# A change to a kernel

A Trainium2 kernel in raw Bass. Each change is traced through the code before it is run; then its result is given, and at the end why.

## The inputs

From the reference program:

~~~python
kernel_name = 'mk_seq_preln_d1_jaxref_r8_23dd58'
~~~

The reference program's inputs, by name, type and shape:

~~~text
L0_attn_hidden: float32 [8, 512, 128]
L0_attn_w_norm_in: float32 [128]
L0_attn_w_in_proj: float32 [128, 1544]
L0_attn_conv_w: float32 [256, 1, 4]
L0_attn_conv_b: float32 [256]
L0_attn_w_dt: float32 [8, 256]
L0_attn_b_dt: float32 [256]
L0_attn_A_log: float32 [8]
L0_attn_D: float32 [8]
L0_attn_w_norm_out: float32 [256]
L0_attn_w_out_proj: float32 [256, 128]
L0_ffn_gate_w: float32 [128, 4]
L0_ffn_gate_b: float32 [4]
L0_ffn_sw1: float32 [2, 128, 512]
L0_ffn_sb1: float32 [2, 512]
L0_ffn_sw2: float32 [2, 512, 128]
L0_ffn_sb2: float32 [2, 128]
L0_ffn_rw1: float32 [4, 128, 512]
L0_ffn_rb1: float32 [4, 512]
L0_ffn_rw2: float32 [4, 512, 128]
L0_ffn_rb2: float32 [4, 128]
~~~

## The kernel

This version passes the check below. Parts that the changes do not touch are left out, as marked.

~~~python
from contextlib import ExitStack
import numpy as np
import concourse.bass as bass
from concourse import mybir
ALU = mybir.AluOpType
ACT = mybir.ActivationFunctionType
AX_X = mybir.AxisListType.X
F32 = mybir.dt.float32
F32R = mybir.dt.float32r
BF16 = mybir.dt.bfloat16
P = 128
NCH = 4
SEQ = NCH * P
DI = 256
NB = DI // P
NH = 8
NP = NH // 2
HD = DI // NH
NS = 64
NG = 6
NE = 4
NF = 4
# ... lines 23 to 26 left out
CHUNKS_FROM = 12
LATE = 4
LN_EPS = 1e-5
RMS_EPS = float(np.finfo(np.float32).eps)
CLAMP = 30.0
Z0, DT0, X0, B0, C0, WCOLS = 0, 256, 512, 768, 1280, 1792
def nth(s, per, k):
    if isinstance(s, int) and s * per + k <= 0:
        return None
    return s * per + k
def is_seq(s, n):
    return isinstance(s, int) and s == n
def build(nc, a, out):
    n_seq = a["hidden"].shape[0]
    x_dram = a["hidden"].rearrange("s (c p) d -> s p c d", p=P)
    out_dram = out.rearrange("s (c p) d -> s p c d", p=P)
    with ExitStack() as ctx:
        def sb(name, shape, dt=F32):
            return ctx.enter_context(nc.sbuf_tensor(name, shape, dt))
        def sem(name):
            return ctx.enter_context(nc.semaphore(name))
        bank = [ctx.enter_context(nc.psum_tensor(f"bank{i}", [P, 512], F32)) for i in range(8)]
        HID = bank[0:2]
        FOUT = bank[2]
        TR = bank[3]
        MAIN = bank[4:8]
        TR_BF = TR[:, 0:256].bitcast(BF16)
        B2_BF = MAIN[2][:, 0:256].bitcast(BF16)
        ident = sb("ident", [P, P])
        ident_bf = sb("ident_bf", [P, P], BF16)
        ones = sb("ones", [P, P])
# ... lines 58 to 60 left out
        pick_head = sb("pick_head", [3 * NH, NH, P], BF16)
# ... lines 62 to 66 left out
        CT = sb("CT", [P, NP, SEQ])
        w_raw = CT[:].rearrange("p n t -> p (n t)")[:, 0:1544]
        wh = sb("wh", [P, WCOLS], F32R)
        wl = sb("wl", [P, WCOLS], F32R)
# ... lines 71 to 80 left out
        conv_w = sb("conv_w", [P, NB, TAPS])
        w_dt = sb("w_dt", [NH, DI])
        wdtT = sb("wdtT", [NH, P])
        b_dt = sb("b_dt", [P, DI])
# ... lines 85 to 91 stand in the diff
        gw_sum = sb("gw_sum", [P, NE])
        gw_f = sb("gw_f", [P, NE])
# ... lines 94 to 115 left out
        hTh = sb("hTh", [P, SEQ], F32R)
        hTl = sb("hTl", [P, SEQ], F32R)
# ... lines 118 to 129 stand in the diff
        rem2 = sb("rem2", [P, NCH, NH])
        lparts = sb("lparts", [P, NCH, 3, NH], BF16)
        lT = sb("lT", [3 * NH, SEQ], BF16)
        btok = sb("btok", [P, NP * P])
# ... lines 134 to 146 stand in the diff
        x1 = late_part(NCH * P).rearrange("p (c d) -> p c d", c=NCH)
        st2 = sb("st2", [P, NCH, 6])
# ... lines 149 to 153 left out
        fTh = sb("fTh", [P, SEQ], F32R)
        fTl = sb("fTl", [P, SEQ], F32R)
# ... lines 156 to 176 left out
        rows_in, win_in, wdt_in, wf_in, small_in = (sem(n) for n in ("rows_in", "win_in", "wdt_in", "wf_in", "small_in"))
# ... lines 178 to 190 left out
        hTl_ready = sem("hTl_ready")
        xr_scales = sem("xr_scales")
        xr_ready = sem("xr_ready")
        proj_psum = sem("proj_psum")
        xpad_ready = sem("xpad_ready")
        sz_ready = sem("sz_ready")
        dtv_ready = sem("dtv_ready")
        b_ready = sem("b_ready")
# ... lines 199 to 204 stand in the diff
        dt_exp = sem("dt_exp")
# ... lines 206 to 212 stand in the diff
        seg_psum = sem("seg_psum")
# ... lines 214 to 216 left out
        btok_ready = sem("btok_ready")
# ... lines 218 to 232 stand in the diff
        x1_ready = sem("x1_ready")
# ... lines 234 to 274 left out
        def at(k):
            return slice(k * P, (k + 1) * P)
        @block.sync
        def _(sp_eng):
# ... lines 279 to 281 left out
            sp_eng.dma_start(x_in[:], x_dram[0]).then_inc(x_loaded, 16)
            sp_eng.dma_start(w_raw, a["w_in_proj"]).then_inc(win_in, 16)
            r = 0
            for v in src:
                sp_eng.dma_start(rows[r:r + v.shape[0], :], v).then_inc(rows_in, 16)
                r += v.shape[0]
# ... lines 288 to 294 stand in the diff
            sp_eng.dma_start(w_out_raw[:], a["w_out_proj"].rearrange("(b p) o -> p b o", p=P)).then_inc(small_in, 16)
            sp_eng.dma_start(wf_raw[:, 0, 0:2, :], a["sw1"].rearrange("n d f -> d n f")).then_inc(wf_in, 16)
            sp_eng.dma_start(wf_raw[:, 0, 2:6, :], a["rw1"].rearrange("n d f -> d n f")).then_inc(wf_in, 16)
            sp_eng.dma_start(wf_raw[:, 1, 0:2, :].rearrange("p n (b o) -> p n b o", o=P),
                             a["sw2"].rearrange("n (b p) o -> p n b o", p=P)).then_inc(wf_in, 16)
            sp_eng.dma_start(wf_raw[:, 1, 2:6, :].rearrange("p n (b o) -> p n b o", o=P),
                             a["rw2"].rearrange("n (b p) o -> p n b o", p=P)).then_inc(wf_in, 16)
            def body(s, prev, older):
                if s is not None and not is_seq(s, n_seq - 1):
                    sp_eng.wait_ge(xr_ready, nth(s, 4, 4))
                    sp_eng.dma_start(x_in[:], x_dram[s + 1]).then_inc(x_loaded, 16)
                if older is not None:
                    sp_eng.wait_ge(out_ready, nth(older, 1, 1))
                    sp_eng.dma_start(out_dram[older], out_t).then_inc(out_stored, 16)
            bodies(sp_eng, body)
            sp_eng.wait_ge(out_stored, 16 * n_seq)
        @block.tensor
        def _(pe):
            mm = nc.tensor.matmul
            def split(dst, stat_h, stat_l, mov_h, mov_l):
                mm(dst, stat_h, mov_l, start=True, stop=False)
# ... lines 316 to 323 stand in the diff
                ins.then_inc(hnT_psum, 1)
            def proj(s, j):
                dst = MAIN[j % 4 if j > 1 else 1 - j]
# ... lines 327 to 351 stand in the diff
                ins.then_inc(proj_psum, 1)
# ... lines 353 to 362 stand in the diff
                    pe.wait_ge(out_ready, nth(older, 1, 1))
                elif prev is not None:
                    pe.wait_ge(gate_logits, nth(prev, 2, 2))
                if is_seq(s, 0):
                    pe.wait_ge(tables_set, 10)
                pe.wait_ge(dt_steps, nth(s, 3, 3))
# ... lines 369 to 375 stand in the diff
                ins.then_inc(lT_psum, 1)
            def segments(s, c):
                for hf in range(2):
                    dst = MAIN[hf]
                    if c == 0 and hf == 0:
                        pe.wait_ge(lT_ready, nth(s, 1, 1))
# ... lines 382 to 388 stand in the diff
                        ins = mm(dst[:, at(n)], pick_head[:, 2 * n + hf, :], lT[:, at(c)], start=True, stop=True)
                    ins.then_inc(seg_psum, 1)
            def b_tokens(s, c):
# ... lines 392 to 399 stand in the diff
            def gram(s, c, prev):
                if c == 0:
                    pe.wait_ge(c2_ready, nth(s, 3, 3))
                    if prev is not None:
                        pe.wait_ge(wbc_ready, nth(prev, 4, 4))
                else:
                    pe.wait_ge(mg_ready, nth(s, 8, 2 * c))
                for n in range(NP):
                    for hf in range(2):
                        q = slice(NS * hf, NS * hf + NS)
# ... lines 410 to 421 stand in the diff
                    for n in range(NP):
# ... lines 423 to 455 stand in the diff
                ins.then_inc(fT_psum, 1)
            def gate(prev):
                pe.wait_ge(fTl_ready, nth(prev, 1, 1))
                for c in range(NCH):
                    ins = split(TR[:, c * NE:(c + 1) * NE], fTh[:, at(c)], fTl[:, at(c)], gwh[:], gwl[:])
                ins.then_inc(gate_psum, 1)
            def g_transposes(s, prev):
# ... lines 463 to 465 left out
                for c in range(NCH):
                    ins = nc.tensor.transpose(B2_BF[0:3 * NE, at(c)], gparts[:, c, :, :].rearrange("p a h -> p (a h)"), ident_bf[:])
# ... lines 468 to 476 left out
            def first(prev, b):
# ... lines 478 to 485 left out
            def second(prev, b):
# ... lines 487 to 498 left out
                mm(FOUT[:], w2h[:, g, k, :], act_l[:, r, :], start=begins, stop=False)
                mm(FOUT[:], w2l[:, g, k, :], act_h[:, r, :], start=False, stop=False)
# ... lines 501 to 507 stand in the diff
                    pe.wait_ge(wf_in, 4 * 16)
# ... lines 509 to 511 left out
                dst = HID[g % 2]
                mm(dst[:], neg_ones[:], wf_raw[:, 0, g, :], start=True, stop=False)
                for k in range(NF):
                    b = g * NF + k
                    ins = mm(dst[:, at(k)], b1[:, b:b + 1].to_broadcast([P, P]), ident[:], start=False, stop=k == NF - 1)
                ins.then_inc(fold_psum, 1)
            def out_transposes(prev, older):
# ... lines 519 to 523 left out
                for c in range(NCH):
                    ins = nc.tensor.transpose(TR[:, at(c)], acc[:, at(c)], ident[:])
                ins.then_inc(outT_psum, 1)
            def scan_part(s, prev, older, i):
# ... lines 528 to 551 left out
                if i >= CHUNKS_FROM:
                    c, step = divmod(i - CHUNKS_FROM, 3)
                    if step == 0:
                        segments(s, c)
# ... lines 556 to 564 stand in the diff
                        y_product(s, c)
            def body(s, prev, older):
# ... lines 567 to 595 left out
                if s is not None:
# ... lines 597 to 605 stand in the diff
            nc.tensor.transpose(MAIN[0][:, 0:35], rows[:], ident[0:35, 0:35]).then_inc(cols_psum, 1)
            hn_transposes(0)
            pe.wait_ge(w_scaled, 1)
            nc.tensor.transpose(MAIN[1][0:NH, 0:P], w_raw[:, 1536:1544], ident[:]).then_inc(wdtT_psum, 1)
            pe.wait_ge(wdtT_set, 1)
            pe.wait_ge(wdt_in, 16)
            mm(MAIN[2][:, 0:DI], wdtT[:], w_dt[:], start=True, stop=True).then_inc(wdt_psum, 1)
            bodies(pe, body)
        @block.scalar
        def _(act):
# ... lines 616 to 620 left out
            def w1_high(g):
                act.wait_ge(fold_set, g + 1)
                nc.scalar.copy(w1h[:, g, :], wf_raw[:, 0, g, :]).then_inc(fh_set, 1)
            def hT(s):
                act.wait_ge(hnT_psum, nth(s, 1, 1))
                nc.scalar.copy(hTh[:], TR[:]).then_inc(hTh_ready, 1)
            def x_copy(s, b):
                act.wait_ge(proj_psum, nth(s, 14, b + 1))
                nc.scalar.copy(xpad[:, b, TAPS - 1:], MAIN[1 - b][:]).then_inc(xpad_ready, 1)
# ... lines 630 to 648 stand in the diff
                act.wait_ge(dt_exp, nth(s, 1, 1))
                nc.scalar.activation(sp[:], sp[:], ACT.Ln, bias=1.0).then_inc(dt_log, 1)
            def gate_exps(prev):
                act.wait_ge(gate_logits, nth(prev, 2, 2))
# ... lines 653 to 664 stand in the diff
            def relu(prev, b):
# ... lines 666 to 669 left out
            def keep_x1(prev, older):
# ... lines 671 to 673 left out
                nc.scalar.copy(x1_kept[:], x1).then_inc(x1_kept_ready, 1)
            def shared_out(prev):
                act.wait_ge(second_done, nth(prev, NBLK, 8))
                if (v := nth(prev, 1, 0)) is not None:
                    act.wait_ge(outT_psum, v)
# ... lines 679 to 685 stand in the diff
                        act.wait_ge(mg_ready, v)
                    if c > 0 and hf == 0:
                        act.wait_ge(xw_ready, nth(s, 6, 2 * c))
                    for n in range(NP):
                        ins = nc.scalar.activation(decay[:, hf, n, :], MAIN[hf][:, at(n)], ACT.Exp, bias=lneg[:, c, 2 * n + hf:2 * n + hf + 1])
                    ins.then_inc(decay_ready, 1)
# ... lines 692 to 718 stand in the diff
                    if is_seq(s, 0):
                        w2_high()
                    chunk_decays(s)
                if i >= CHUNKS_FROM:
# ... lines 723 to 730 stand in the diff
                for i in range(NBLK):
# ... lines 732 to 749 left out
                        softplus(s)
# ... lines 751 to 757 stand in the diff
            act.wait_ge(wdtT_psum, 1)
            nc.scalar.copy(wdtT[:], MAIN[1][0:NH, 0:P]).then_inc(wdtT_set, 1)
            act.wait_ge(cols_set, 1)
            nc.scalar.activation(b2sh[:], b2s[:, 0:1], ACT.Identity, bias=b2s[:, 1:2]).then_inc(b2_set, 1)
# ... lines 762 to 768 stand in the diff
        def _(dve):
            v_ = nc.vector
            def split_small():
                dve.wait_ge(a_set, 1)
                v_.tensor_scalar(a_neg[:], a_exp[:], -1.0 / HD, None, ALU.mult).then_inc(a_set, 1)
                dve.wait_ge(gfold_psum, 1)
                v_.tensor_tensor(gw_sum[:], FOUT[:, 0:NE], gb[:], ALU.add).then_inc(gfold_set, 1)
# ... lines 776 to 816 left out
            def conv(s, b, taps):
                for k in taps:
                    done = TAPS * b + k
                    if k == 0:
                        dve.wait_ge(xpad_ready, nth(s, 2, b + 1))
                        v_.tensor_scalar(cv[:, b, :], xpad[:, b, 0:SEQ], conv_w[:, b, 0:1], conv_b[:, b:b + 1], ALU.mult, ALU.add)\
                            .then_inc(conv_step, 1)
                    else:
# ... lines 825 to 835 stand in the diff
                v_.tensor_tensor(dtv[:], dtv[:], sp[:], ALU.max).then_inc(dt_steps, 1)
                dve.wait_ge(dt_steps, nth(s, 3, 1))
                v_.tensor_reduce(dsum[:], dtv[:].rearrange("p c (h d) -> p (c h) d", d=HD), AX_X, ALU.add).then_inc(dt_steps, 1)
                dve.wait_ge(dt_steps, nth(s, 3, 2))
                v_.tensor_tensor(dta[:].rearrange("p (c h) -> p c h", h=NH), dsum[:].rearrange("p (c h) -> p c h", h=NH),
                                 a_neg[:].unsqueeze(1).to_broadcast([P, NCH, NH]), ALU.mult).then_inc(dt_steps, 1)
            def three_parts(src, parts, r1, r2, steps, s, per, first):
                v_.tensor_copy(parts[:, :, 0, :], src).then_inc(steps, 1)
                dve.wait_ge(steps, nth(s, per, first + 1))
                v_.tensor_tensor(r1[:], src, parts[:, :, 0, :], ALU.subtract).then_inc(steps, 1)
                dve.wait_ge(steps, nth(s, per, first + 2))
                v_.tensor_copy(parts[:, :, 1, :], r1[:]).then_inc(steps, 1)
                dve.wait_ge(steps, nth(s, per, first + 3))
                v_.tensor_tensor(r2[:], r1[:], parts[:, :, 1, :], ALU.subtract).then_inc(steps, 1)
# ... lines 850 to 856 stand in the diff
                v_.tensor_copy(lT[:], TR_BF[0:3 * NH, :]).then_inc(lT_ready, 1)
            def c_copy(s, b):
                dve.wait_ge(proj_psum, nth(s, 14, b + 11))
                v_.tensor_copy(CT[:, b, :], MAIN[b][:]).then_inc(c_ready, 1)
            def attend(s, c, step):
                if step == 1:
                    for hf in range(2):
                        dve.wait_ge(g_psum, nth(s, 8, 2 * c + hf + 1))
                        dve.wait_ge(decay_masked, nth(s, 8, 2 * c + hf + 1))
                        if hf == 0 and (v := nth(s, 4, c)) is not None:
                            dve.wait_ge(y_psum, v)
                        v_.tensor_tensor(mg[:, hf, :, :].rearrange("p n l -> p (n l)"), MAIN[2 + hf][:],
                                         decay[:, hf, :, :].rearrange("p n l -> p (n l)"), ALU.mult).then_inc(mg_ready, 1)
                if step == 2:
                    if c < NCH - 1:
                        first = (0, 2, 5)[c]
                        if c > 0:
                            v_.tensor_tensor(state_m[:], state[:], tdx[:, c, :].unsqueeze(2).to_broadcast([P, NP, 2 * HD]),
                                             ALU.mult).then_inc(state_step, 1)
                            dve.wait_ge(state_step, nth(s, 8, first + 1))
                            first += 1
                        dve.wait_ge(s_psum, nth(s, 3, c + 1))
                        own = MAIN[1][:, 0:256].rearrange("p (n d) -> p n d", n=NP)
                        for t in range(2):
                            q, d = slice(64 * t, 64 * t + 64), slice(HD * t, HD * t + HD)
                            if c == 0:
                                v_.tensor_copy(state[q, :, d], own[q, :, d]).then_inc(state_step, 1)
                            else:
# ... lines 885 to 911 stand in the diff
                dve.wait_ge(o_psum, nth(prev, 1, 1))
# ... lines 913 to 915 left out
                for c in range(NCH):
                    v_.scalar_tensor_tensor(x1[:, c, :], MAIN[2][:, at(c)], rstd[:, c:c + 1], xr[:, c, :], ALU.mult, ALU.add)\
# ... lines 918 to 942 left out
            def top_two(prev):
                def step(k):
# ... lines 945 to 977 left out
            def routed_out(prev, e):
                dve.wait_ge(second_done, nth(prev, NBLK, 12 + 4 * e))
                dve.wait_ge(wbc_ready, nth(prev, 4, 4))
                if (v := nth(prev, 4, e)) is not None:
                    dve.wait_ge(acc_ready, v)
                v_.scalar_tensor_tensor(term, FOUT[:], b2r[:, e:e + 1], wbc[:, e, :], ALU.add, ALU.mult).then_inc(term_ready, 1)
            def store(prev):
# ... lines 985 to 988 left out
                v_.tensor_tensor(out_t.rearrange("p c d -> p (c d)"), TR[:], x1_kept[:].rearrange("p c d -> p (c d)"), ALU.add)\
# ... lines 990 to 1002 stand in the diff
                if i == 8:
# ... lines 1004 to 1016 left out
            def body(s, prev, older):
                for i in range(NBLK):
# ... lines 1019 to 1045 left out
                    if s is not None:
# ... lines 1047 to 1052 left out
                        if i == NBLK - 1 and not is_seq(s, n_seq - 1):
                            hT_low(s + 1)
                    if older is not None and i == 3 + LAG:
# ... lines 1056 to 1065 stand in the diff
            v_.tensor_scalar(w_raw, w_raw, wn_in, None, ALU.mult).then_inc(w_scaled, 1)
            norm1_apply(0)
            dve.wait_ge(w_scaled, 1)
            v_.tensor_copy(wh[:, X0:], w_raw[:, 256:1536]).then_inc(wh_set, 1)
            dve.wait_ge(wh_set, 1)
            v_.tensor_tensor(wl[:, X0:], w_raw[:, 256:1536], f(wh[:, X0:]), ALU.subtract).then_inc(weights_set, 1)
            hT_low(0)
            v_.tensor_copy(wh[:, 0:256], w_raw[:, 0:256]).then_inc(wh_set, 1)
# ... lines 1074 to 1081 left out
        def _(pool):
# ... lines 1083 to 1119 left out
                pool.wait_ge(ln2_v, nth(prev, 1, 1))
                g.tensor_tensor(rs2[:], v2[:], half[:, 0:NCH], ALU.pow).then_inc(ln2_rs, 1)
# ... lines 1122 to 1132 stand in the diff
                        pool.wait_ge(xs_ready, nth(s, 2, 2))
                    pool.wait_ge(decay_ready, nth(s, 8, 2 * c + hf + 1))
                    if c < NCH - 1:
                        if hf == 0 and (v := nth(s, 3, c)) is not None:
                            pool.wait_ge(s_psum, v)
                        g.tensor_tensor(xw[:, :, hf, :], xs[:, c, :].rearrange("p (n t d) -> p n t d", n=NP, t=2)[:, :, hf, :],
                                        decay[:, hf, :, P - 1:P].to_broadcast([P, NP, HD]), ALU.mult).then_inc(xw_ready, 1)
# ... lines 1140 to 1150 left out
            def body(s, prev, older):
                last = is_seq(s, n_seq - 1)
# ... lines 1153 to 1156 left out
                if is_seq(s, 0):
                    w2_low()
                for i in range(CHUNKS_FROM, NBLK):
# ... lines 1160 to 1166 stand in the diff
                        rsqrt1(s + 1)
                    if prev is not None and i in (15 + LAG, 19 + LAG):
# ... lines 1169 to 1176 left out
def kernel(**inputs):
# ... lines 1178 to 1182 left out
    for name in ["L0_attn_" + n for n in _INS] + ["L0_ffn_" + n for n in _FFN]:
        v = np.ascontiguousarray(inputs[name])
        arrays[name + "_dram"] = v
        args[name.split("_", 2)[2]] = nc.dram_tensor(name + "_dram", v.shape, _mybir.dt.from_np(v.dtype), kind="ExternalInput").ap()
# ... lines 1187 to 1190 left out
~~~

## The check

Each version is built for the chip and then run in the instruction-level simulator with its race detector on. The run must end, and the outputs must be finite and agree with the reference within bounds. A version can fail by a data race, a semaphore race, a deadlock, NaN or inf, wrong values, a read of memory that it has not written, or a refusal by the build. The simulator fills memory that was never written with NaN and refuses most reads of bytes that still belong to an earlier tile.

## Change 1, to the kernel above

~~~diff
--- before.py
+++ after.py
@@ -85,7 +85,7 @@
         a_log = sb("a_log", [P, NH])
         a_exp = sb("a_exp", [P, NH])
         a_neg = sb("a_neg", [P, NH])
-        d_bc = sb("d_bc", [P, NH])
+        d_col = sb("d_col", [P, NB])
         w_out_raw = sb("w_out_raw", [P, NB, P])
         w_out = sb("w_out", [P, NB, P])
         gw = sb("gw", [P, NE])
@@ -118,12 +118,11 @@
         xpad = sb("xpad", [P, NB, TAPS - 1 + SEQ])
         cv = sb("cv", [P, NB, SEQ])
         xs = sb("xs", [P, NCH, DI])
-        sz = sb("sz", [P, NCH, DI])
+        szT = sb("szT", [P, NB, SEQ])
         dtv = sb("dtv", [P, NCH, DI])
         sp = sb("sp", [P, NCH, DI])
         dsum = sb("dsum", [P, NCH * NH])
         dta = sb("dta", [P, NCH * NH])
-        ecs = sb("ecs", [P, NCH, NH])
         lneg = sb("lneg", [P, NCH, NH])
         tdx = sb("tdx", [P, NCH, NP])
         rem1 = sb("rem1", [P, NCH, NH])
@@ -134,13 +133,11 @@
         decay = sb("decay", [P, 2, NP, P])
         mg = sb("mg", [P, 2, NP, P])
         xw = sb("xw", [P, NP, 2, HD])
-        xd = sb("xd", [P, DI])
+        grow = sb("grow", [P, NP, P])
+        CTe = sb("CTe", [P, NP, P])
         state = sb("state", [P, NP, 2 * HD])
         state_m = sb("state_m", [P, NP, 2 * HD])
-        yt = sb("yt", [P, DI])
-        yz = sb("yz", [P, DI])
-        junk = sb("junk", [P, DI])
-        ssq = sb("ssq", [P, NCH])
+        sq = sb("sq", [P, NB, SEQ])
         msq = sb("msq", [P, NCH])
         rstd = sb("rstd", [P, NCH])
         yT = sb("yT", [P, NB, SEQ])
@@ -199,6 +196,7 @@
         c_ready = sem("c_ready")
         c2_ready = sem("c2_ready")
         conv_step = sem("conv_step")
+        xT_ready = sem("xT_ready")
         xtok_psum = sem("xtok_psum")
         xs_ready = sem("xs_ready")
         dt_clamped = sem("dt_clamped")
@@ -206,7 +204,11 @@
         dt_log = sem("dt_log")
         dt_steps = sem("dt_steps")
         lcs_psum = sem("lcs_psum")
-        ecs_ready = sem("ecs_ready")
+        lneg_ready = sem("lneg_ready")
+        tdx_ready = sem("tdx_ready")
+        grow_psum = sem("grow_psum")
+        grow_ready = sem("grow_ready")
+        cte_ready = sem("cte_ready")
         lpart_steps = sem("lpart_steps")
         lT_psum = sem("lT_psum")
         lT_ready = sem("lT_ready")
@@ -218,15 +220,13 @@
         g_psum = sem("g_psum")
         mg_ready = sem("mg_ready")
         xw_ready = sem("xw_ready")
-        xd_ready = sem("xd_ready")
         y_psum = sem("y_psum")
         s_psum = sem("s_psum")
         state_step = sem("state_step")
         y_steps = sem("y_steps")
         yz_ready = sem("yz_ready")
-        ssq_ready = sem("ssq_ready")
-        yT_psum = sem("yT_psum")
-        yT_ready = sem("yT_ready")
+        sq_ready = sem("sq_ready")
+        ssq_psum = sem("ssq_psum")
         o_psum = sem("o_psum")
         msq_ready = sem("msq_ready")
         rstd_ready = sem("rstd_ready")
@@ -288,7 +288,9 @@
             sp_eng.dma_start(w_dt[:], a["w_dt"]).then_inc(wdt_in, 16)
             sp_eng.dma_start(b_dt[:], a["b_dt"].partition_broadcast(P)).then_inc(small_in, 16)
             sp_eng.dma_start(a_log[:], a["A_log"].partition_broadcast(P)).then_inc(small_in, 16)
-            sp_eng.dma_start(d_bc[:], a["D"].partition_broadcast(P)).then_inc(small_in, 16)
+            for h in range(NH):
+                q, b = h % 4, h // 4
+                sp_eng.dma_start(d_col[q * HD:(q + 1) * HD, b:b + 1], a["D"][h:h + 1].partition_broadcast(HD)).then_inc(small_in, 16)
             sp_eng.dma_start(gb[:], a["gate_b"].partition_broadcast(P)).then_inc(small_in, 16)
             sp_eng.dma_start(gw[:], a["gate_w"]).then_inc(small_in, 16)
             sp_eng.dma_start(conv_w[:], a["conv_w"].rearrange("(b p) one k -> p b (one k)", p=P)).then_inc(small_in, 16)
@@ -316,8 +318,8 @@
                 mm(dst, stat_l, mov_h, start=False, stop=False)
                 return mm(dst, stat_h, mov_h, start=False, stop=True)
             def hn_transposes(s):
-                if (v := nth(s, 4, -1)) is not None:
-                    pe.wait_ge(yT_ready, v)
+                if (v := nth(s, 3, 0)) is not None:
+                    pe.wait_ge(grow_ready, v)
                 for c in range(NCH):
                     pe.wait_ge(hn_ready, nth(s, 4, c + 1))
                     ins = nc.tensor.transpose(TR[:, at(c)], hn[:, c, :], ident[:])
@@ -327,25 +329,31 @@
                 pe.wait_ge(hTl_ready, nth(s, 1, 1))
                 if is_seq(s, 0) and j in (0, 2):
                     pe.wait_ge(weights_set, 1 + j // 2)
-                if j == 1 and (v := nth(s, 4, 0)) is not None:
-                    pe.wait_ge(yz_ready, v)
+                if j == 1 and (v := nth(s, 8, 0)) is not None:
+                    pe.wait_ge(y_steps, v)
                 if j == 0 and (v := nth(s, 8, 0)) is not None:
                     pe.wait_ge(decay_ready, v)
                 if j == 2 and (v := nth(s, 4, 0)) is not None:
                     pe.wait_ge(x1_ready, v)
                 if j in (4, 5):
                     pe.wait_ge(xpad_ready, nth(s, 2, 2))
-                if j in (6, 7, 8, 9):
-                    pe.wait_ge(dtv_ready, nth(s, 4, j - 5))
+                if j in (6, 7):
+                    pe.wait_ge(dtv_ready, nth(s, 2, j - 5))
+                if j in (8, 9):
+                    pe.wait_ge(sz_ready, nth(s, 2, j - 7))
                 if j >= 10:
                     dst = MAIN[j - 10]
                     last, k = ((b_ready, 3), (b_ready, 4), (xs_ready, 1), (xs_ready, 2))[j - 10]
                     pe.wait_ge(last, nth(s, 2 if last is xs_ready else 4, k))
                 if j < 2:
                     ins = split(dst[:], wh[:, X0 + j * P:X0 + (j + 1) * P], wl[:, X0 + j * P:X0 + (j + 1) * P], hTh[:], hTl[:])
+                elif j < 4:
+                    for k in range(2):
+                        c = 2 * (j - 2) + k
+                        ins = split(dst[:, k * DI:(k + 1) * DI], hTh[:, at(c)], hTl[:, at(c)], wh[:, DT0:DT0 + DI], wl[:, DT0:DT0 + DI])
                 elif j < 6:
-                    c = j - 2
-                    ins = split(dst[:], hTh[:, at(c)], hTl[:, at(c)], wh[:, 0:512], wl[:, 0:512])
+                    k = Z0 + (j - 4) * P
+                    ins = split(dst[:], wh[:, k:k + P], wl[:, k:k + P], hTh[:], hTl[:])
                 else:
                     k = B0 + (j - 6) * P
                     ins = split(dst[:], wh[:, k:k + P], wl[:, k:k + P], hTh[:], hTl[:])
@@ -353,10 +361,10 @@
             def x_tokens(s, i):
                 pe.wait_ge(b_ready, nth(s, 4, i + 1))
                 if i == 0:
-                    pe.wait_ge(conv_step, nth(s, 8, 8))
+                    pe.wait_ge(xT_ready, nth(s, 2, 2))
                 for j in range(2):
                     for b in range(NB):
-                        ins = nc.tensor.transpose(MAIN[2 + i][:, at(2 * j + b)], cv[:, b, at(2 * i + j)], ident[:])
+                        ins = nc.tensor.transpose(MAIN[2 + i][:, at(2 * j + b)], yT[:, b, at(2 * i + j)], ident[:])
                 ins.then_inc(xtok_psum, 1)
             def lcs(s, prev, older):
                 if older is not None:
@@ -369,7 +377,7 @@
                 mm(TR[:, 0:32], upto[:], dta[:], start=True, stop=True)
                 mm(TR[:, 32:64], ones[:], dta[:], start=True, stop=True).then_inc(lcs_psum, 1)
             def l_transposes(s):
-                pe.wait_ge(ecs_ready, nth(s, 4, 4))
+                pe.wait_ge(tdx_ready, nth(s, 2, 2))
                 pe.wait_ge(lpart_steps, nth(s, 5, 5))
                 for c in range(NCH):
                     ins = nc.tensor.transpose(TR_BF[0:3 * NH, at(c)], lparts[:, c, :, :].rearrange("p a h -> p (a h)"), ident_bf[:])
@@ -382,7 +390,7 @@
                         pe.wait_ge(c_ready, nth(s, 1, 1))
                         pe.wait_ge(c2_ready, nth(s, 3, 1))
                     if c > 0 and hf == 0:
-                        pe.wait_ge(y_steps, nth(s, 10, 1 if c == 1 else 3 * c - 3))
+                        pe.wait_ge(y_steps, nth(s, 8, 2 * c))
                     if c > 0 and hf == 1:
                         pe.wait_ge(state_step, nth(s, 8, (2, 5, 8)[c - 1]))
                     for n in range(NP):
@@ -392,8 +400,8 @@
                 if c == 0:
                     pe.wait_ge(lT_ready, nth(s, 1, 1))
                     pe.wait_ge(b_ready, nth(s, 4, 4))
-                if c > 1:
-                    pe.wait_ge(yT_ready, nth(s, 4, c - 1))
+                else:
+                    pe.wait_ge(grow_ready, nth(s, 3, c))
                 for n in range(NP):
                     ins = nc.tensor.transpose(TR[:, at(n)], BT[:, n, at(c)], ident[:])
                 ins.then_inc(btok_psum, 1)
@@ -410,12 +418,13 @@
                         ins = mm(MAIN[2 + hf][:, at(n)], BT[q, n, at(c)], CT[q, n, at(c)], start=True, stop=True)
                         if n == NP - 1:
                             ins.then_inc(g_psum, 1)
+            def growth_rows(s, c):
+                pe.wait_ge(btok_ready, nth(s, 3, c))
+                for n in range(NP):
+                    ins = mm(TR[:, at(n)], pick_head[:, 2 * n:2 * n + 2, 0:NS], lT[:, at(c)], start=True, stop=True)
+                ins.then_inc(grow_psum, 1)
             def y_product(s, c):
                 pe.wait_ge(decay_ready, nth(s, 8, 2 * c + 2))
-                if c > 0:
-                    pe.wait_ge(state_step, nth(s, 8, (2, 5, 8)[c - 1]))
-                    for n in range(NP):
-                        mm(MAIN[0][:, 256 + n * 64:320 + n * 64], CT[:, n, at(c)], state[:, n, :], start=True, stop=True)
                 if c < NCH - 1:
                     pe.wait_ge(btok_ready, nth(s, 3, c + 1))
                     pe.wait_ge(xw_ready, nth(s, 6, 2 * c + 2))
@@ -423,33 +432,37 @@
                         ins = mm(MAIN[1][:, n * 64:(n + 1) * 64], btok[:, at(n)], xw[:, n, :, :].rearrange("p t d -> p (t d)"),
                                  start=True, stop=True)
                     ins.then_inc(s_psum, 1)
-                pe.wait_ge(mg_ready, nth(s, 8, 2 * c + 2))
-                for hf in range(2):
-                    for n in range(NP):
-                        h = 2 * n + hf
-                        ins = mm(MAIN[0][:, h * HD:(h + 1) * HD], mg[:, hf, n, :], xs[:, c, h * HD:(h + 1) * HD],
-                                 start=True, stop=True)
+                if c > 0:
+                    pe.wait_ge(state_step, nth(s, 8, (2, 5, 8)[c - 1]))
+                    pe.wait_ge(cte_ready, nth(s, 3, c))
+                for b in range(NB):
+                    if c > 0:
+                        for k in range(2):
+                            n = 2 * b + k
+                            mm(MAIN[0][64 * k:64 * k + 64, at(b)], state[:, n, :], CTe[:, n, :], start=True, stop=False)
+                    if b == 0:
+                        pe.wait_ge(mg_ready, nth(s, 8, 2 * c + 2))
+                    for q in range(4):
+                        h = 4 * b + q
+                        ins = mm(MAIN[0][HD * q:HD * q + HD, at(b)], xs[:, c, h * HD:(h + 1) * HD], mg[:, h % 2, h // 2, :],
+                                 start=c == 0, stop=True)
                 ins.then_inc(y_psum, 1)
-            def y_transposes(s, c):
-                if c < NCH - 2:
-                    pe.wait_ge(btok_ready, nth(s, 3, c + 2))
-                elif c < NCH - 1 or is_seq(s, n_seq - 1):
-                    pe.wait_ge(yT_ready, nth(s, 4, c))
-                else:
-                    pe.wait_ge(hTl_ready, nth(s + 1, 1, 1))
-                pe.wait_ge(yz_ready, nth(s, 4, c + 1))
+            def sum_squares(s, c):
+                if c == 0 and is_seq(s, n_seq - 1):
+                    pe.wait_ge(grow_ready, nth(s, 3, 3))
+                pe.wait_ge(sq_ready, nth(s, 4, c + 1))
                 for b in range(NB):
-                    ins = nc.tensor.transpose(TR[:, at(b)], yz[:, at(b)], ident[:])
-                ins.then_inc(yT_psum, 1)
+                    ins = mm(TR[:, c:c + 1], sq[:, b, at(c)], ones[:, 0:1], start=(b == 0), stop=(b == NB - 1))
+                if c == NCH - 1:
+                    ins.then_inc(ssq_psum, 1)
             def out_projection(s):
                 pe.wait_ge(mg_ready, nth(s, 8, 8))
-                pe.wait_ge(yT_ready, nth(s, 4, 4))
+                pe.wait_ge(yz_ready, nth(s, 4, 4))
                 for c in range(NCH):
                     for b in range(NB):
                         ins = mm(MAIN[2][:, at(c)], yT[:, b, at(c)], w_out[:, b, :], start=(b == 0), stop=(b == NB - 1))
                 ins.then_inc(o_psum, 1)
             def f_transposes(s, prev):
-                pe.wait_ge(yT_ready, nth(prev, 4, 4))
                 for c in range(NCH):
                     pe.wait_ge(fn_ready, nth(prev, 4, c + 1))
                     ins = nc.tensor.transpose(TR[:, at(c)], fn[:, c, :], ident[:])
@@ -501,7 +514,7 @@
                 mm(FOUT[:], w2h[:, g, k, :], act_h[:, r, :], start=False, stop=ends).then_inc(second_done, 1)
             def fold_gate():
                 pe.wait_ge(zeros_set, 12)
-                pe.wait_ge(small_in, 7 * 16)
+                pe.wait_ge(small_in, 14 * 16)
                 mm(FOUT[:, 0:NE], neg_ones[:], gw[:], start=True, stop=True).then_inc(gfold_psum, 1)
             def fold_bias(g):
                 if g == 0:
@@ -556,9 +569,9 @@
                         if c < NCH - 1:
                             b_tokens(s, c)
                     if step == 1:
-                        if c > 0:
-                            y_transposes(s, c - 1)
                         gram(s, c, prev)
+                        if c < NCH - 1:
+                            growth_rows(s, c + 1)
                     if step == 2:
                         if c == NCH - 1 and not is_seq(s, n_seq - 1):
                             hn_transposes(s + 1)
@@ -597,9 +610,11 @@
                     ahead = not is_seq(s, n_seq - 1)
                     if ahead:
                         proj(s + 1, 0)
-                    y_transposes(s, NCH - 1)
+                    for c in range(NCH - 1):
+                        sum_squares(s, c)
                     if ahead:
                         proj(s + 1, 1)
+                    sum_squares(s, NCH - 1)
                     out_projection(s)
             pe.wait_ge(tables_set, 1)
             pe.wait_ge(rows_in, 7 * 16)
@@ -630,19 +645,25 @@
             def fT(prev):
                 act.wait_ge(fT_psum, nth(prev, 1, 1))
                 nc.scalar.activation(fTh[:], TR[:], ACT.Identity, bias=1.0).then_inc(fTh_ready, 1)
-            def silu_z(s, c):
-                act.wait_ge(proj_psum, nth(s, 14, c + 3))
-                nc.scalar.activation(sz[:, c, :], MAIN[(c + 2) % 4][:, 0:DI], ACT.Silu).then_inc(sz_ready, 1)
+            def silu_z(s, b):
+                act.wait_ge(proj_psum, nth(s, 14, b + 5))
+                if (v := nth(s, 4, 0)) is not None:
+                    act.wait_ge(yz_ready, v)
+                nc.scalar.activation(szT[:, b, :], MAIN[b][:], ACT.Silu).then_inc(sz_ready, 1)
+            def silu_x(s, b):
+                act.wait_ge(conv_step, nth(s, 8, 4 * b + 4))
+                if (v := nth(s, 1, 0)) is not None:
+                    act.wait_ge(o_psum, v)
+                nc.scalar.activation(yT[:, b, :], cv[:, b, :], ACT.Silu).then_inc(xT_ready, 1)
             def b_copy(s, b):
                 act.wait_ge(proj_psum, nth(s, 14, b + 7))
                 nc.scalar.copy(BT[:, b, :], MAIN[(b + 2) % 4][:]).then_inc(b_ready, 1)
             def c_copy(s, b):
                 act.wait_ge(proj_psum, nth(s, 14, b + 11))
                 nc.scalar.copy(CT[:, b, :], MAIN[b][:]).then_inc(c2_ready, 1)
-            def silu_x(s, i):
+            def xs_copy(s, i):
                 act.wait_ge(xtok_psum, nth(s, 2, i + 1))
-                nc.scalar.activation(xs[:, 2 * i:2 * i + 2, :].rearrange("p c d -> p (c d)"), MAIN[2 + i][:], ACT.Silu)\
-                    .then_inc(xs_ready, 1)
+                nc.scalar.copy(xs[:, 2 * i:2 * i + 2, :].rearrange("p c d -> p (c d)"), MAIN[2 + i][:]).then_inc(xs_ready, 1)
             def softplus(s):
                 act.wait_ge(dt_clamped, nth(s, 1, 1))
                 nc.scalar.activation(sp[:], sp[:], ACT.Exp).then_inc(dt_exp, 1)
@@ -653,12 +674,11 @@
                 nc.scalar.activation(gexp[:], lg[:], ACT.Exp).then_inc(gate_exp, 1)
             def chunk_decays(s):
                 act.wait_ge(lcs_psum, nth(s, 1, 1))
-                nc.scalar.activation(ecs[:].rearrange("p c h -> p (c h)"), TR[:, 0:32], ACT.Exp).then_inc(ecs_ready, 1)
-                nc.scalar.mul(lneg[:].rearrange("p c h -> p (c h)"), TR[:, 0:32], -1.0).then_inc(ecs_ready, 1)
+                nc.scalar.mul(lneg[:].rearrange("p c h -> p (c h)"), TR[:, 0:32], -1.0).then_inc(lneg_ready, 1)
                 tot = TR[:, 32:64].rearrange("p (c n t) -> p c n t", n=NP, t=2)
                 for t in range(2):
                     q = slice(64 * t, 64 * t + 64)
-                    nc.scalar.activation(tdx[q, :, :], tot[q, :, :, t], ACT.Exp).then_inc(ecs_ready, 1)
+                    nc.scalar.activation(tdx[q, :, :], tot[q, :, :, t], ACT.Exp).then_inc(tdx_ready, 1)
             def weight_copy(prev, e):
                 act.wait_ge(wbc_psum, nth(prev, 4, e + 1))
                 nc.scalar.copy(wbc[:, e, :], MAIN[3 - e % 2][:]).then_inc(wbc_ready, 1)
@@ -679,7 +699,7 @@
                 nc.scalar.activation(acc, FOUT[:], ACT.Identity, bias=b2sum[:], scale=0.5).then_inc(shared_ready, 1)
             def decays(s, c):
                 if c == 0:
-                    act.wait_ge(ecs_ready, nth(s, 4, 2))
+                    act.wait_ge(lneg_ready, nth(s, 1, 1))
                 for hf in range(2):
                     act.wait_ge(seg_psum, nth(s, 8, 2 * c + hf + 1))
                     if hf == 0 and (v := nth(s, 8, 2 * c)) is not None:
@@ -692,27 +712,31 @@
                 if c < NCH - 1:
                     act.wait_ge(btok_psum, nth(s, 3, c + 1))
                     nc.scalar.copy(btok[:], TR[:]).then_inc(btok_ready, 1)
-            def y_out(s, c):
+            def growth(s, c):
+                act.wait_ge(grow_psum, nth(s, 3, c))
+                if (v := nth(s, 3, c - 1)) is not None:
+                    act.wait_ge(cte_ready, v)
+                nc.scalar.activation(grow[:].rearrange("p n l -> p (n l)"), TR[:], ACT.Exp).then_inc(grow_ready, 1)
+            def squares(s, c):
                 act.wait_ge(yz_ready, nth(s, 4, c + 1))
-                nc.scalar.activation(junk[:], yz[:], ACT.Square, accum_out=ssq[:, c:c + 1]).then_inc(ssq_ready, 1)
-                act.wait_ge(yT_psum, nth(s, 4, c + 1))
-                nc.scalar.copy(yT[:, :, at(c)], TR[:, 0:DI].rearrange("p (b t) -> p b t", t=P)).then_inc(yT_ready, 1)
+                if c == 0 and (v := nth(s, 1, 0)) is not None:
+                    act.wait_ge(ssq_psum, v)
+                nc.scalar.activation(sq[:, :, at(c)], yT[:, :, at(c)], ACT.Square).then_inc(sq_ready, 1)
             def scan_part(s, i):
                 if i == 0:
                     x_copy(s, 0)
                     x_copy(s, 1)
                 if i == 2:
                     nc.scalar.preload_act_table_set("silu_and_others")
-                    silu_z(s, 0)
-                    silu_z(s, 1)
                 if i in (3, 4):
-                    silu_z(s, i - 1)
+                    silu_z(s, i - 3)
+                    silu_x(s, i - 3)
                 if i == 4:
                     b_copy(s, 0)
                     b_copy(s, 1)
                 if i in (5, 6):
                     b_copy(s, i - 3)
-                    silu_x(s, i - 5)
+                    xs_copy(s, i - 5)
                 if i in (7, 8, 9):
                     c_copy(s, i - 6)
                 if i == 10:
@@ -723,8 +747,11 @@
                     c, step = divmod(i - CHUNKS_FROM, 3)
                     if step == 0:
                         decays(s, c)
-                    if step == 1 and c > 0:
-                        y_out(s, c - 1)
+                    if step == 1:
+                        if c > 0:
+                            squares(s, c - 1)
+                        if c < NCH - 1:
+                            growth(s, c + 1)
                     if step == 2 and c == NCH - 1 and not is_seq(s, n_seq - 1):
                         hT(s + 1)
             def body(s, prev, older):
@@ -751,7 +778,7 @@
                     if prev is not None and i == 7 + LATE + LAG:
                         shared_out(prev)
                 if s is not None:
-                    y_out(s, NCH - 1)
+                    squares(s, NCH - 1)
             act.wait_ge(cols_psum, 1)
             nc.scalar.copy(cols[:], MAIN[0][:, 0:35]).then_inc(cols_set, 1)
             hT(0)
@@ -762,7 +789,7 @@
             act.wait_ge(b2_set, 1)
             nc.scalar.mul(b2sum[:], b2sh[:], 0.5).then_inc(b2_set, 1)
             act.wait_ge(b2_set, 2)
-            act.wait_ge(small_in, 7 * 16)
+            act.wait_ge(small_in, 14 * 16)
             nc.scalar.activation(a_exp[:], a_log[:], ACT.Exp).then_inc(a_set, 1)
             bodies(act, body)
         @block.vector
@@ -825,11 +852,12 @@
                         dve.wait_ge(conv_step, nth(s, 8, done))
                         v_.scalar_tensor_tensor(cv[:, b, :], xpad[:, b, k:k + SEQ], conv_w[:, b, k:k + 1], cv[:, b, :],
                                                 ALU.mult, ALU.add).then_inc(conv_step, 1)
-            def dt_add(s, c):
-                dve.wait_ge(sz_ready, nth(s, 4, c + 1))
-                v_.tensor_tensor(dtv[:, c, :], MAIN[(c + 2) % 4][:, DI:2 * DI], b_dt[:], ALU.add).then_inc(dtv_ready, 1)
+            def dt_add(s, i):
+                dve.wait_ge(proj_psum, nth(s, 14, i + 3))
+                v_.tensor_tensor(dtv[:, 2 * i:2 * i + 2, :], MAIN[2 + i][:].rearrange("p (c d) -> p c d", c=2),
+                                 b_dt[:].unsqueeze(1).to_broadcast([P, 2, DI]), ALU.add).then_inc(dtv_ready, 1)
             def dt_clamp(s):
-                dve.wait_ge(dtv_ready, nth(s, 4, 4))
+                dve.wait_ge(dtv_ready, nth(s, 2, 2))
                 v_.tensor_scalar(sp[:], dtv[:], CLAMP, None, ALU.min).then_inc(dt_clamped, 1)
             def dt_decay(s):
                 dve.wait_ge(dt_log, nth(s, 1, 1))
@@ -850,7 +878,7 @@
                 dve.wait_ge(steps, nth(s, per, first + 4))
                 v_.tensor_copy(parts[:, :, 2, :], r2[:]).then_inc(steps, 1)
             def l_parts(s):
-                dve.wait_ge(ecs_ready, nth(s, 4, 4))
+                dve.wait_ge(tdx_ready, nth(s, 2, 2))
                 three_parts(TR[:, 0:32].rearrange("p (c h) -> p c h", h=NH), lparts, rem1, rem2, lpart_steps, s, 5, 0)
             def lT_copy(s):
                 dve.wait_ge(lT_psum, nth(s, 1, 1))
@@ -885,27 +913,16 @@
                                 v_.tensor_tensor(state[q, :, d], own[q, :, d], state_m[q, :, d], ALU.add).then_inc(state_step, 1)
                         dve.wait_ge(state_step, nth(s, 8, first + 2))
                     dve.wait_ge(y_psum, nth(s, 4, c + 1))
-                    dve.wait_ge(xd_ready, nth(s, 4, c + 1))
                     if c == 0:
-                        v_.tensor_tensor(yt[:], MAIN[0][:, 0:DI], xd[:], ALU.add).then_inc(y_steps, 1)
-                        dve.wait_ge(y_steps, nth(s, 10, 1))
-                    else:
-                        first = 3 * c - 2
-                        v_.tensor_tensor(yt[:].rearrange("p (h d) -> p h d", h=NH),
-                                         MAIN[0][:, DI:2 * DI].rearrange("p (h d) -> p h d", h=NH),
-                                         ecs[:, c, :].unsqueeze(2).to_broadcast([P, NH, HD]), ALU.mult).then_inc(y_steps, 1)
-                        dve.wait_ge(y_steps, nth(s, 10, first + 1))
-                        v_.tensor_tensor(yt[:], MAIN[0][:, 0:DI], yt[:], ALU.add).then_inc(y_steps, 1)
-                        dve.wait_ge(y_steps, nth(s, 10, first + 2))
-                        v_.tensor_tensor(yt[:], yt[:], xd[:], ALU.add).then_inc(y_steps, 1)
-                        dve.wait_ge(y_steps, nth(s, 10, first + 3))
-                    if (v := nth(s, 4, c)) is not None:
-                        dve.wait_ge(ssq_ready, v)
-                        dve.wait_ge(yT_psum, v)
-                    v_.tensor_tensor(yz[:], yt[:], sz[:, c, :], ALU.mult).then_inc(yz_ready, 1)
+                        dve.wait_ge(xT_ready, nth(s, 2, 2))
+                    for b in range(NB):
+                        v_.scalar_tensor_tensor(yT[:, b, at(c)], yT[:, b, at(c)], d_col[:, b:b + 1], MAIN[0][:, at(b)],
+                                                ALU.mult, ALU.add).then_inc(y_steps, 1)
+                    dve.wait_ge(y_steps, nth(s, 8, 2 * c + 2))
+                    v_.tensor_tensor(yT[:, :, at(c)], yT[:, :, at(c)], szT[:, :, at(c)], ALU.mult).then_inc(yz_ready, 1)
             def mean_square(s):
-                dve.wait_ge(ssq_ready, nth(s, 4, 4))
-                v_.tensor_scalar(msq[:], ssq[:], 1.0 / DI, RMS_EPS, ALU.mult, ALU.add).then_inc(msq_ready, 1)
+                dve.wait_ge(ssq_psum, nth(s, 1, 1))
+                v_.tensor_scalar(msq[:], TR[:, 0:NCH], 1.0 / DI, RMS_EPS, ALU.mult, ALU.add).then_inc(msq_ready, 1)
             def add_residual(prev):
                 if is_seq(prev, 0):
                     dve.wait_ge(fl_set, NG + 1)
@@ -990,13 +1007,9 @@
                     .then_inc(out_ready, 1)
             def scan_part(s, i):
                 last = is_seq(s, n_seq - 1)
-                if i == 2:
+                if i == 3:
                     dt_add(s, 0)
                     dt_add(s, 1)
-                if i == 3:
-                    dt_add(s, 2)
-                if i == 4:
-                    dt_add(s, 3)
                     dt_clamp(s)
                 if i == 7:
                     c_copy(s, 0)
@@ -1056,10 +1069,10 @@
                         routed_out(older, 3)
                     if prev is not None and i in (15 + LAG, 19 + LAG):
                         routed_out(prev, (i - 15 - LAG) // 4)
+                if prev is not None:
+                    routed_out(prev, 2)
                 if s is not None:
                     mean_square(s)
-                if prev is not None:
-                    routed_out(prev, 2)
             norm1(0)
             dve.wait_ge(cols_set, 1)
             dve.wait_ge(win_in, 16)
@@ -1122,11 +1135,14 @@
             def rsqrt_y(s):
                 pool.wait_ge(msq_ready, nth(s, 1, 1))
                 g.tensor_tensor(rstd[:], msq[:], half[:, 0:NCH], ALU.pow).then_inc(rstd_ready, 1)
-            def skip(s, c):
+            def grown(s, c):
+                pool.wait_ge(grow_ready, nth(s, 3, c))
+                if c == 1:
+                    pool.wait_ge(c_ready, nth(s, 1, 1))
+                    pool.wait_ge(c2_ready, nth(s, 3, 3))
                 if (v := nth(s, 4, c)) is not None:
-                    pool.wait_ge(yz_ready, v)
-                g.tensor_tensor(xd[:].rearrange("p (h d) -> p h d", h=NH), xs[:, c, :].rearrange("p (h d) -> p h d", h=NH),
-                                d_bc[:].unsqueeze(2).to_broadcast([P, NH, HD]), ALU.mult).then_inc(xd_ready, 1)
+                    pool.wait_ge(y_psum, v)
+                g.tensor_tensor(CTe[:], CT[:, :, at(c)], grow[:], ALU.mult).then_inc(cte_ready, 1)
             def weigh(s, c):
                 for hf in range(2):
                     if c == 0 and hf == 0:
@@ -1160,7 +1176,8 @@
                     c, step = divmod(i - CHUNKS_FROM, 3)
                     if s is not None and step == 0:
                         weigh(s, c)
-                        skip(s, c)
+                        if c > 0:
+                            grown(s, c)
                     if is_seq(s, 0) and i < CHUNKS_FROM + NG:
                         w1_low(i - CHUNKS_FROM)
                     if s is not None and i == 16 and not last:
~~~

### Trace

1. Hunks in diff order.
 - `d_bc` becomes `d_col` [P, NB]; `sz`, `ecs`, `xd`, `yt`, `yz`, `junk`, `ssq` go; `szT`, `grow`, `CTe`, `sq` come.
 - Semaphores for x, lneg, tdx, growth, CTe and squares are added; `ecs_ready`, `xd_ready`, `ssq_ready`, `yT_psum` and `yT_ready` go.
 - Eight D loads replace one; `small_in` targets become 14*16.
 - PE: `hn_transposes`, `proj`, `x_tokens`, `l_transposes`, `segments` and `b_tokens` get new waits; `growth_rows`, a transposed `y_product` and `sum_squares` are new; `y_transposes` goes; the tail order changes.
 - ACT: `silu_z`, `silu_x`, `xs_copy`, `chunk_decays`, `growth`, `squares`.
 - DVE: `dt_add` in pairs, `attend` step 2, `mean_square` from TR, `routed_out(prev, 2)` moved before it.
 - Pool: `skip` becomes `grown`.

2. Small loads. Issues on `small_in`: b_dt 1, a_log 1, D 8, gb 1, gw 1, conv_w 1, w_out 1, which is 14, matching `14 * 16`. For h=5, q=1 and b=1, so partitions 32:64 of column 1 get D[5]. DVE waits `a_set`, which ACT increments after its 14*16 wait, so `d_col` is written before its read. Closed.

3. Projection banks. j=0,1 go to MAIN[1], MAIN[0]; j=2,3 to MAIN[2], MAIN[3] (dt); j=4,5 to MAIN[0], MAIN[1] (z); j=6..9 to MAIN[2], [3], [0], [1]. `dt_add(s, i)` reads MAIN[2+i] after proj_psum i+3, and j=6,7 wait dtv_ready 1,2. `silu_z(s, b)` reads MAIN[b] after proj_psum b+5, and j=8,9 wait sz_ready 1,2. j=1 of the next sequence overwrites MAIN[0] after y_steps 8s. The counts agree.

4. The DVE wait on `sz_ready` went away with the old `dt_add`. Does anything order `szT` before the gating multiply? PE waits sz_ready 2 at j=9, and DVE later waits y_psum from that PE stream. Ordered.

5. yT as home of x. `silu_x` writes it after o_psum of the previous sequence; `x_tokens` reads it after xT_ready 2. DVE overwrites it only after y_psum, later in the PE stream, where matmuls complete in program order. The in-place DVE pair is separated by `dve.wait_ge(y_steps, nth(s, 8, 2 * c + 2))`. Square reads wait yz_ready. Closed.

6. TR rotation. b_tokens(0), btok_ready 1, growth_rows(1), grow_ready 1, b_tokens(1), btok_ready 2, growth_rows(2), grow_ready 2, b_tokens(2), btok_ready 3, growth_rows(3), grow_ready 3, then hn_transposes(s+1). Each write follows the previous reader. `sum_squares` follows hTl_ready via proj(s+1, 0), or grow_ready 3 for the last sequence. `mean_square` reads after ssq_psum; f_transposes waits fn_ready, which lies behind msq, rstd and x1. The visible lines hold.

7. Layout and PSUM flags in `y_product`. State output lands at partitions 64k for n=2b+k, and head 4b+q lands at 32q, so the state halves line up with the heads. At c>0, b=0 starts both halves, adds four heads, then b=1 starts. The Trainium skill's PSUM page says a first matmul clears written bits over the bank and the quadrants written; by the time b=1 clears them, b=0 needs no more additions. No wrong sum. Starts at 0, 32, 64 and 96 are the column tiles that the skill's TensorE page lists.

8. `grow` and `CTe`. growth(2) waits cte_ready 3s+1 before rewriting `grow`; grown(c) waits y_psum 4s+c, so PE has finished with the previous `CTe`. PE waits cte_ready 3s+c before reading. For s=0: growth(1) has no wait, growth(2) waits 1, growth(3) waits 2. Closed.

9. `state`, whose read moved inside `y_product`. The old text ran `mm(MAIN[0][:, 256 + n * 64:320 + n * 64], CT[:, n, at(c)], state[:, n, :], ...)` before the products that carry `ins.then_inc(s_psum, 1)`. The new text issues those products first, increments s_psum, then waits state_step and cte_ready, and only then reads `state[:, n, :]`. Question: what now keeps DVE from overwriting `state` during that read?
 DVE at step 2, c=1: state_m is computed, state_step reaches 3, `dve.wait_ge(s_psum, nth(s, 3, c + 1))` is met at 2, and then `v_.tensor_tensor(state[q, :, d], own[q, :, d], state_m[q, :, d], ALU.add)` writes both halves. `dve.wait_ge(y_psum, nth(s, 4, c + 1))` stands after these writes.

10. Other candidate orderings for s=0, c=1. DVE's earlier waits at step 1 are g_psum 3 and 4, decay_masked, and y_psum 1; none concerns the state reads of y_product(1). The PE wait `state_step` 2 orders the read after chunk 0's write but says nothing about chunk 1's. cte_ready 1 and mg_ready 4 are conditions on PE and do not hold DVE. After s_psum 2, PE still has to issue four state matmuls, two of them (b=1) behind mg_ready and four head products, while DVE is free to write. The order that the old issue sequence gave through s_psum is lost. The same holds at c=2 with s_psum 3 and state_step 5. At c=0 there is no state read, and at c=3 no state write.

11. Remaining places. The DVE tail move: routed_out(prev, 1) runs inside the body at 19+LAG, which points to second_done 20 also coming in the same PE body, ahead of `sum_squares`; PE's hidden lines are not guessed at. `silu_x(s, 1)` ahead of b_copy(0) needs conv_step 8; the conv placement is left out, and no cycle appears in the printed lines. The 3-D stationary `pick_head[:, 2 * n:2 * n + 2, 0:NS]` gives 128 columns; the Trainium skill does not say otherwise.

12. Weighing. Bank counts, `small_in` and the TR rotation close. The read of `state` by PE and its rewrite by DVE in chunks 1 and 2 of every sequence have no semaphore between them in the needed direction, on any schedule. The race detector should meet it at the first sequence's chunk 1; wrong values would only be its consequence. A hidden deadlock ranks well below. The forecast is a data race on `state`.

Verdict before the run: it fails with a data race (chance of passing: 6 in 100).

### Result

The version was refused by the build.

~~~text
AssertionError: matmul: the stationary operand (lhsT) lowers to [[1024, 24], [128, 2], [1, 64]], which must be a [K, M] pattern with exactly one free dimension (got 3 dims including the partition dim); slice or rearrange lhsT so its free dims merge (the compiler back end: "RHS AP can only have one free dimension")
  line 264, in bodies: body(0, None, None)
  line 585, in body: scan_part(s, prev, older, i)
  line 574, in scan_part: growth_rows(s, c + 1)
  line 424, in growth_rows: ins = mm(TR[:, at(n)], pick_head[:, 2 * n:2 * n + 2, 0:NS], lT[:, at(c)], start=True, stop=True)
~~~

## Trying a fix

The assertion at line 424 refuses `pick_head[:, 2 * n:2 * n + 2, 0:NS]` as stationary operand. Its row has NH * P = 1024 elements; it takes two heads 128 apart but only 64 columns of each, so `[128, 2]` and `[1, 64]` cannot merge. `growth_rows` brought the line. Each head needs its own matmul, into partitions 0:64 and 64:128, where `CT` holds heads 2n and 2n+1. The other printed new stationary slices have one free dimension. The build stopped before the race of steps 9 and 10 could show: `y_product` now increments `s_psum` before it reads `state`. DVE must therefore also wait for `y_psum` c + 1 before rewriting `state` when c > 0. Hoisting the state matmuls instead would let the `start=True` of b=1 clear b=0's written bits.

~~~diff
--- before.py
+++ after.py
@@ -422,5 +422,6 @@
                 pe.wait_ge(btok_ready, nth(s, 3, c))
                 for n in range(NP):
-                    ins = mm(TR[:, at(n)], pick_head[:, 2 * n:2 * n + 2, 0:NS], lT[:, at(c)], start=True, stop=True)
+                    for hf in range(2):
+                        ins = mm(TR[NS * hf:NS * hf + NS, at(n)], pick_head[:, 2 * n + hf, 0:NS], lT[:, at(c)], start=True, stop=True)
                 ins.then_inc(grow_psum, 1)
             def y_product(s, c):
@@ -905,4 +906,6 @@
                             first += 1
                         dve.wait_ge(s_psum, nth(s, 3, c + 1))
+                        if c > 0:
+                            dve.wait_ge(y_psum, nth(s, 4, c + 1))
                         own = MAIN[1][:, 0:256].rearrange("p (n d) -> p n d", n=NP)
                         for t in range(2):
~~~

Each growth matmul now has a [24, 64] stationary operand, and the last of eight still carries the single `grow_psum` increment. The `y_psum` wait closes the write after read on `state`. It adds no cycle: `y_product(c)` needs `mg_ready` from step 1 and `state_step` from chunk c - 1, both earlier on DVE. The remaining risk is another fault hidden by the build stop, in a left-out wait or in the partition-tiled outputs. Chance of passing: 77 in 100.

The patched version passed the check.

The pass confirms the cure of the refusal: each head now has its own matmul. The added `y_psum` wait supplies the order that steps 9 and 10 found missing. In chunks 1 and 2 it also holds DVE's `state` update behind the head products of b=1, though only the state reads had to finish, the last of which follow the head products of b=0. No run tested either hunk alone, so none showed the race itself, and the patched version was not run on a chip.

## Why change 1 failed

The deciding rule comes from the message: outside DoubleRow, a stationary operand must lower to exactly one free dimension, whatever its column count. Before the change, `segments` met it by taking one head and all its columns.

The second rule is that a semaphore covers only the work ordered before its increment. The old `y_product` read `state` ahead of the products that signal `s_psum`, so DVE's wait on it covered that read too.

On a chip. The build refuses this version, so no program exists and nothing reaches a chip.

The trace in hindsight. Step 11 went wrong. It noted that the slice "gives 128 columns" and took that as enough. Only the column count was checked; whether the free dims merge was not. The declaration `[3 * NH, NH, P]` read against `0:NS` already shows the gap between the two heads. The SBUF page of the Trainium skill gives engine operands several step and count pairs, so the stationary limit itself comes from the message.

Steps 9 and 10 hold by the printed code, and the patched version adds the missing wait, but no run executed the program without it. Step 12 ranked this race first although a build refusal precedes any execution.

To carry over. When a change slices a 3-D tensor as a matmul's stationary operand, write out its step and count pairs and check that the free dims merge into one; the column count alone does not settle it.
